# A change to a kernel

A Trainium2 kernel in Tile for eight cores. Each change is traced through the code before it is run; then its result is given, and at the end why.

## The inputs

From the reference program:

~~~python
kernel_name = 'mk_recurrent_d1_jaxref_r4_8e75fa'
~~~

The reference program's inputs, by name, type and shape, before any split over the cores:

~~~text
L0_attn_x: bfloat16 [8, 1024, 256]
L0_attn_Wq: bfloat16 [256, 256]
L0_attn_Wk: bfloat16 [256, 256]
L0_attn_Wv: bfloat16 [256, 256]
L0_attn_Wo: bfloat16 [256, 256]
L0_attn_rel_emb: bfloat16 [32, 16]
L0_ffn_router_weight: bfloat16 [8, 256]
L0_ffn_gate_up_proj: bfloat16 [8, 512, 256]
L0_ffn_down_proj: bfloat16 [8, 256, 256]
~~~

## The kernel

This version passes the check below. Lines that stand in the diff are not repeated here, as marked.

~~~python
import numpy as np
import ml_dtypes
from math import log
import concourse.bass as bass
from concourse import mybir
F32 = mybir.dt.float32
BF = mybir.dt.bfloat16
I32 = mybir.dt.int32
U32 = mybir.dt.uint32
ACT = mybir.ActivationFunctionType
ALU = mybir.AluOpType
AX = mybir.AxisListType
BFN = ml_dtypes.bfloat16
S, D, H, HD, E, F = 1024, 256, 16, 16, 8, 256
NT = S // 128
NSL = 23
RW = 258
MESH = ("core_a", "core_b", "hbm")
GROUP = [list(range(8))]
def input_shard_spec():
    return {
        "L0_attn_x": (MESH, None, None),
        "L0_ffn_gate_up_proj": (MESH, None, None),
        "L0_ffn_down_proj": (MESH, None, None),
    }
def _rope_table():
    inv = 1.0 / 10000.0 ** (np.arange(0, HD, 2, dtype=np.float32) / HD)
    fr = np.outer(np.arange(S, dtype=np.float32), inv)
    emb = np.concatenate([fr, fr], -1)
    blk = np.concatenate([np.cos(emb).T, np.sin(emb).T], 0)
    return np.tile(blk, (4, 1)).astype(np.float32)
def _buckets():
    rp = np.arange(256)
    large = 16 + (np.log(np.maximum(rp.astype(np.float32), 1.0) / np.float32(16)) / np.float32(log(8)) * np.float32(16)).astype(np.int32)
    return np.where(rp < 16, rp, np.minimum(large, 31))
def _bias_onehot():
    b = _buckets()
    o = np.zeros((33, 384), np.float32)
    for j in range(383):
        d = j - 127
        if d < 0:
            o[32, j] = 1.0
        else:
            o[b[d], j] += 1.0
            o[31, j] -= 1.0
    return o
def _dupsum():
    r = np.arange(128)
    return ((r[:, None] // 32 == r[None] // 32) & (r[:, None] % 16 == r[None] % 16)).astype(np.float32)
def _bf_consts():
    i = np.eye(128, dtype=np.float32)
    u = np.triu(np.ones((128, 128), np.float32), 1)
    return np.concatenate([i, i[::-1], _dupsum(), u, np.ones((128, 128), np.float32)], 1).astype(BFN)
def _row_ids():
    t = np.arange(NT)[None, :, None] * 128 + np.arange(128)[:, None, None]
    return (t + 1024 * np.arange(2)[None, None, :]).astype(np.int32)
def _small_consts():
    e = np.arange(8, dtype=np.float32)
    t = np.arange(24, dtype=np.float32)
    return np.tile(np.concatenate([e, t])[None], (128, 1)).astype(np.float32)
def kernel(tc, ins, outs):
    nc = tc.nc
    x = ins["L0_attn_x"]
    out = outs[0]
    c_bf = nc.inline_tensor(_bf_consts(), name="c_bf")
    c_rope = nc.inline_tensor(_rope_table(), name="c_rope")
    c_oh = nc.inline_tensor(_bias_onehot().astype(BFN), name="c_bias_onehot")
    c_rid = nc.inline_tensor(_row_ids().reshape(128, 16), name="c_rid")
    c_sm = nc.inline_tensor(_small_consts(), name="c_small")
# ... lines 70 to 82 stand in the diff
            return t if dt == F32 else t[:].bitcast(BF)
        xb = kp.tile([128, NT, D], BF, name="xb")
        xr = x[0].rearrange("(t p) d -> p t d", p=128)
        cbf = cp.tile([128, 640], BF, name="cbf")
        ident, flip, dup, utri, ones = (cbf[:, i * 128:(i + 1) * 128] for i in range(5))
        wraw = {}
        for nm in ("Wq", "Wk", "Wv", "Wo"):
            wraw[nm] = cp.tile([128, 2, D], BF, name="w_" + nm)
        def loadw(eng, nm):
            eng.dma_start(out=wraw[nm][:], in_=ins["L0_attn_" + nm][:, :].rearrange("(b p) n -> p b n", p=128))
        gu = cp.tile([128, 4, D], BF, name="gu")
        dn = cp.tile([128, 2, F], BF, name="dn")
        rw = cp.tile([E, D], BF, name="rw")
        rope = [cp.tile([128, 512], F32, name="rope%d" % n) for n in range(2)]
        oh = cp.tile([33, 384], BF, name="oh")
        rel = cp.tile([33, H], BF, name="rel")
        sm = cp.tile([128, 32], F32, name="sm")
        rid = cp.tile([128, 16], I32, name="rid")
# ... lines 101 to 141 stand in the diff
            rstd = tp.tile([128, 4], F32, name="rstd%d" % hf, bufs=1)
            for i in range(4):
                nc.vector.bn_stats(st[:, i, :], xb[:, 4 * hf + i, :])
# ... lines 145 to 277 stand in the diff
                for j in range(4):
# ... lines 279 to 391 stand in the diff
            cc.remote_dma_broadcast_einops(yall[:], ymine[:].rearrange("p t d -> p (t d)"), remote_sem=recv, repeat="R p f -> S p R f")
            cc.wait_inc(recv, 16, acquire=[yall[:]])
        nc.sync.dma_start(out=out[:, :, :].rearrange("r (t p) d -> p r t d", p=128), in_=yall[:].rearrange("p r (t d) -> p r t d", t=NT))
~~~

## The check

Each version is built for the chip and then run in the instruction-level simulator with its race detector on. The run must end, and the outputs must be finite and agree with the reference within bounds. A version can fail by a data race, a semaphore race, a deadlock, NaN or inf, wrong values, a read of memory that it has not written, or a refusal by the build. The simulator fills memory that was never written with NaN and refuses most reads of bytes that still belong to an earlier tile. Tile gives a tile its slot at its first write; tiles of one tag take their slots in the order in which the code first writes them, while other ready work may be reordered; a deadlock over slots is found when the kernel is built. The race detector takes semaphore waits and drains, with what follows from them, as order. Queue order serves between TensorE's matmuls and transposes, except in the row-tile case below; on another engine it does not order a compute instruction's write after an earlier compute instruction's read, whatever the distance. It also counts as data races, when nothing orders them, two engines on one PSUM bank and 32-partition quadrant, reads included; two matmuls from different row tiles of one tiling mode into one bank and quadrant; and two Pool instructions in which different Q7 cores both read or both write the same 16 partitions, the cores being counted from each operand's start partition. A wait on an engine's compute instruction covers its earlier compute instructions. Most reads of SBUF or PSUM bytes last written under another tensor's name are refused, padding included.

## Change 1, to the kernel above

~~~diff
--- before.py
+++ after.py
@@ -70,13 +70,15 @@
     eb_dram = nc.dram_tensor("eb_scratch", [16, 384], BF)
     xg_d = nc.dram_tensor("xg_scratch", [NSL * 128, RW], BF)
     y_d = nc.dram_tensor("y_scratch", [2 * S, D], BF)
+    PE, AC, DV, PO, SP = (mybir.EngineType.PE, mybir.EngineType.Activation, mybir.EngineType.DVE, mybir.EngineType.Pool, mybir.EngineType.SP)
     with (
         tc.sbuf_pool(name="const", bufs=1) as cp,
         tc.sbuf_pool(name="keep", bufs=1) as kp,
         tc.sbuf_pool(name="tmp", bufs=2) as tp,
         tc.psum_pool(name="psS", bufs=2) as pS,
-        tc.psum_pool(name="psA", bufs=2) as pA,
-        tc.psum_pool(name="psM", bufs=2) as pM,
+        tc.psum_pool(name="psA", bufs=1) as pA,
+        tc.psum_pool(name="psM", bufs=3) as pM,
+        tc.manual_schedule(engines={PE, AC, DV, PO, SP}),
     ):
         def misc(dt=F32):
             t = pM.tile([128, 512], F32, tag="m")
@@ -101,41 +103,55 @@
         fill = cp.tile([128, RW], BF, name="fill")
         xn = kp.tile([128, NT, 2, RW], BF, name="xn")
         KZ = [[kp.tile([128, 4, 512], BF, name="KZ%d%d" % (g, n)) for n in range(2)] for g in range(4)]
-        nc.vector.memset(rel[:], -30000.0)
-        nc.gpsimd.memset(fill[:], 2.0)
-        nc.sync.dma_start(out=xb[:, 0:4, :], in_=xr[:, 0:4, :])
-        nc.scalar.dma_start(out=cbf[:], in_=c_bf[:, :])
-        nc.scalar.dma_start(out=xb[:, 4:8, :], in_=xr[:, 4:8, :])
-        loadw(nc.sync, "Wq")
-        loadw(nc.scalar, "Wk")
-        nc.sync.dma_start(out=rw[:], in_=ins["L0_ffn_router_weight"][:, :])
-        nc.scalar.dma_start(out=rel[0:32, :], in_=ins["L0_attn_rel_emb"][:, :])
-        nc.sync.dma_start(out=rope[0][:], in_=c_rope[:, 0:512])
-        nc.scalar.dma_start(out=oh[:], in_=c_oh[:, :])
-        nc.scalar.dma_start(out=gu[:], in_=ins["L0_ffn_gate_up_proj"][0].rearrange("(b p) d -> p b d", p=128))
-        nc.sync.dma_start(out=dn[:], in_=ins["L0_ffn_down_proj"][0].rearrange("(b p) d -> p b d", p=128))
-        loadw(nc.scalar, "Wv")
-        nc.sync.dma_start(out=sm[:], in_=c_sm[:, :])
-        nc.scalar.dma_start(out=rid[:], in_=c_rid[:, :])
-        nc.sync.dma_start(out=rope[1][:], in_=c_rope[:, 512:1024])
-        nc.scalar.dma_start(out=xg_d[:, :].rearrange("(s p) d -> p s d", p=128), in_=fill[:].unsqueeze(1).to_broadcast([128, NSL, RW]))
-        loadw(nc.sync, "Wo")
-        for n in range(2):
-            for g in range(4):
-                nc.vector.memset(KZ[g][n][:], 0.0)
-        for t in range(NT):
-            nc.gpsimd.tensor_copy(xn[:, t, :, 256:258].bitcast(I32), rid[:, 2 * t:2 * t + 2].unsqueeze(2))
         xnT = [kp.tile([128, 2, 512], BF, name="xnT%d" % n) for n in range(2)]
+        xnR = [kp.tile([128, 2, 512], BF, name="xnR%d" % n) for n in range(2)]
         QT = [[kp.tile([128, 512], BF, name="QT%d%d" % (g, n)) for n in range(2)] for g in range(4)]
         VA = [kp.tile([128, H, 17], BF, name="VA%d" % t) for t in range(NT)]
         EB = [kp.tile([128, 4, 256], BF, name="EB%d" % g) for g in range(4)]
         wall = kp.tile([128, 8, 1536], BF, name="wall", tag="big")
+        wmine = kp.tile([128, 1536], BF, name="wmine")
         G = [kp.tile([128, D], F32, name="G%d" % t) for t in range(NT)]
         ctx = [kp.tile([128, 2, D], BF, name="ctx%d" % i) for i in range(4)]
         ymine = kp.tile([128, NT, D], BF, name="ymine")
-        mh = tp.tile([128, NT], F32, name="mh", bufs=1)
+        yy = kp.tile([128, 2, NT, D], BF, name="yy")
+        mh = kp.tile([128, NT], F32, name="mh")
+        nc.vector.memset(rel[:], -30000.0)
         nc.gpsimd.memset(mh[:], -0.5)
-        for hf in range(2):
+        nc.gpsimd.memset(fill[:], 2.0)
+        nc.sync.dma_start(out=xb[:, 0:4, :], in_=xr[:, 0:4, :])
+        nc.scalar.dma_start(out=cbf[:], in_=c_bf[:, :])
+        loadw(nc.sync, "Wq")
+        loadw(nc.scalar, "Wk")
+        nc.sync.dma_start(out=rel[0:32, :], in_=ins["L0_attn_rel_emb"][:, :])
+        nc.scalar.dma_start(out=oh[:], in_=c_oh[:, :])
+        nc.scalar.dma_start(out=xb[:, 4:8, :], in_=xr[:, 4:8, :])
+        nc.sync.dma_start(out=rope[0][:], in_=c_rope[:, 0:512])
+        loadw(nc.scalar, "Wv")
+        nc.sync.dma_start(out=rw[:], in_=ins["L0_ffn_router_weight"][:, :])
+        nc.sync.dma_start(out=gu[:], in_=ins["L0_ffn_gate_up_proj"][0].rearrange("(b p) d -> p b d", p=128))
+        nc.sync.dma_start(out=dn[:], in_=ins["L0_ffn_down_proj"][0].rearrange("(b p) d -> p b d", p=128))
+        nc.sync.dma_start(out=sm[:], in_=c_sm[:, :])
+        nc.sync.dma_start(out=rid[:], in_=c_rid[:, :])
+        nc.sync.dma_start(out=xg_d[:, :].rearrange("(s p) d -> p s d", p=128), in_=fill[:].unsqueeze(1).to_broadcast([128, NSL, RW]))
+        nc.vector.memset(KZ[0][0][:], 0.0)
+        nc.vector.memset(KZ[1][0][:], 0.0)
+        nc.gpsimd.memset(KZ[2][0][:].bitcast(F32), 0.0)
+        nc.gpsimd.memset(KZ[3][0][:].bitcast(F32), 0.0)
+        pb = misc()
+        nc.tensor.matmul(pb[0:16, 0:384], lhsT=rel[:], rhs=oh[:], start=True, stop=True)
+        eb0 = tp.tile([16, 384], BF, name="eb0", bufs=1)
+        nc.scalar.activation(eb0[:], pb[0:16, 0:384], ACT.Exp)
+        nc.scalar.dma_start(out=eb_dram[:, :], in_=eb0[:])
+        def padded(nm):
+            wp = cp.tile([128, 2, H, 4, 8], BF, name="p_" + nm)
+            wv = wraw[nm][:].rearrange("p b (h u e) -> p b h u e", h=H, u=2)
+            for b in range(2):
+                nc.gpsimd.tensor_copy(wp[:, b, :, 0:2, :], wv[:, b])
+                nc.gpsimd.tensor_scalar(wp[:, b, :, 2, :], wv[:, b, :, 1, :], -1.0, 0.0, ALU.mult, ALU.add)
+                nc.gpsimd.tensor_copy(wp[:, b, :, 3, :], wv[:, b, :, 0, :])
+            return wp[:].rearrange("p b h u e -> p b (h u e)")
+        lnt = {}
+        def ln_stats(hf):
             st = tp.tile([128, 4, 6], F32, name="st%d" % hf, bufs=1)
             mv = tp.tile([128, 4, 2], F32, name="mv%d" % hf, bufs=1)
             ve = tp.tile([128, 4], F32, name="ve%d" % hf, bufs=1)
@@ -145,133 +161,31 @@
                 nc.vector.bn_aggr(mv[:, i, :], st[:, i, :])
             nc.vector.tensor_scalar(ve[:], mv[:, :, 1], 1e-5, None, ALU.add)
             nc.gpsimd.tensor_tensor(rstd[:], ve[:], mh[:, 0:4], ALU.pow)
+            lnt[hf] = (mv, rstd)
+        def ln_apply(hf):
+            mv, rstd = lnt[hf]
             for i in range(4):
                 t = 4 * hf + i
                 nc.vector.tensor_scalar(xn[:, t, 0, 0:256], xb[:, t, :], mv[:, i, 0:1], rstd[:, i:i + 1], ALU.subtract, ALU.mult)
-                nc.scalar.copy(xn[:, t, 1, 0:256], xn[:, t, 0, 0:256])
             for db in range(2):
                 px = misc(BF)
                 for i in range(4):
                     nc.tensor.transpose(px[:, i * 128:(i + 1) * 128], xn[:, 4 * hf + i, 0, db * 128:(db + 1) * 128], ident)
                 nc.vector.tensor_copy(xnT[hf][:, db, :], px[:, 0:512])
-        prt = misc(BF)
-        rwT = tp.tile([128, 2, E], BF, name="rwT", bufs=1)
-        for b in range(2):
-            nc.tensor.transpose(prt[:, b * 8:b * 8 + 8], rw[:, b * 128:(b + 1) * 128], ident[0:8, 0:8])
-        nc.vector.tensor_copy(rwT[:], prt[:, 0:16].rearrange("p (b e) -> p b e", b=2))
-        plg = misc()
-        for t in range(NT):
-            for b in range(2):
-                nc.tensor.matmul(plg[:, t * 8:t * 8 + 8], lhsT=xnT[t // 4][:, b, (t % 4) * 128:(t % 4) * 128 + 128], rhs=rwT[:, b, :], start=b == 0, stop=b == 1)
-        r1 = lambda shape, dt, nm: tp.tile(shape, dt, name=nm, bufs=1)
-        lg = r1([128, NT, E], F32, "lg")
-        nc.vector.tensor_copy(lg[:], plg[:, 0:64].rearrange("p (t e) -> p t e", t=NT))
-        srt = r1([128, NT, 8], F32, "srt")
-        ix = r1([128, NT, 8], U32, "ix")
-        for t in range(NT):
-            nc.vector.max(srt[:, t, :], lg[:, t, :])
-            nc.vector.max_index(ix[:, t, :], srt[:, t, :], lg[:, t, :])
-        ixf = r1([128, NT, 2], F32, "ixf")
-        nc.vector.tensor_copy(ixf[:], ix[:, :, 0:2])
-        pick = r1([128, NT, 2, E], BF, "pick")
-        nc.vector.tensor_tensor(pick[:].rearrange("p t k e -> p (t k) e"), ixf[:].rearrange("p t k -> p (t k)").unsqueeze(2).to_broadcast([128, 16, 8]),
-                                sm[:, 0:8].unsqueeze(1).to_broadcast([128, 16, 8]), ALU.is_equal)
-        both = r1([128, NT, E], BF, "both")
-        nc.vector.tensor_tensor(both[:], pick[:, :, 0, :], pick[:, :, 1, :], ALU.add)
-        prk = misc()
-        rk = prk[:, 0:72].rearrange("p (t e) -> p t e", e=8)
-        nc.tensor.matmul(rk[:, 0:8, :], lhsT=utri, rhs=both[:], start=True, stop=False, skip_group_check=True)
-        for t in range(NT):
-            nc.tensor.matmul(rk[:, t + 1:9, :], lhsT=ones, rhs=both[:, t, :].unsqueeze(1).to_broadcast([128, 8 - t, E]), start=False, stop=t == NT - 1, skip_group_check=True)
-        ni = r1([128, E], I32, "ni")
-        nc.vector.tensor_scalar(ni[:], rk[:, 8, :], 127.0, None, ALU.add)
-        ns = r1([128, E], I32, "ns")
-        nc.vector.tensor_scalar(ns[:], ni[:], 7, None, ALU.logical_shift_right)
-        nf = r1([128, E], F32, "nf")
-        nc.vector.tensor_copy(nf[:], ns[:])
-        one8 = r1([128, E], F32, "one8")
-        nc.gpsimd.memset(one8[:], 1.0)
-        end = r1([128, E], F32, "end")
-        nc.vector.tensor_tensor_scan(end[:], one8[:], nf[:], 0.0, ALU.mult, ALU.add)
-        beg = r1([128, E], F32, "beg")
-        nc.vector.tensor_tensor(beg[:], end[:], nf[:], ALU.subtract)
-        nc.vector.tensor_scalar(beg[:], beg[:], 128.0, None, ALU.mult)
-        slot = r1([128, NT, E], F32, "slot")
-        nc.vector.tensor_tensor(slot[:], rk[:, 0:8, :], beg[:].unsqueeze(1).to_broadcast([128, NT, E]), ALU.add)
-        sel = r1([128, NT, 2, E], F32, "sel")
-        nc.vector.tensor_tensor(sel[:], pick[:], slot[:].unsqueeze(2).to_broadcast([128, NT, 2, E]), ALU.mult)
-        sid = r1([128, NT, 2], F32, "sid")
-        nc.vector.tensor_reduce(sid[:], sel[:], AX.X, ALU.add)
-        sidx = r1([128, 16], U32, "sidx")
-        nc.vector.tensor_copy(sidx[:], sid[:].rearrange("p t k -> p (t k)"))
-        scat = []
-        for t in range(NT):
-            for k in range(2):
-                i = nc.gpsimd.indirect_dma_start(
-                    out=xg_d[:, :], out_offset=bass.IndirectOffsetOnAxis(ap=sidx[:, 2 * t + k:2 * t + k + 1], axis=0),
-                    in_=xn[:, t, k, :], in_offset=None)
-                for p in scat:
-                    tc.declare_no_dep(i.ins, p.ins, reason="slots are distinct")
-                scat.append(i)
-        cmpt = r1([128, 24, E], F32, "cmpt")
-        nc.vector.tensor_tensor(cmpt[:], end[:].unsqueeze(1).to_broadcast([128, 24, E]), sm[:, 8:32].unsqueeze(2).to_broadcast([128, 24, E]), ALU.is_le)
-        etf = r1([128, 24], F32, "etf")
-        nc.vector.tensor_reduce(etf[:], cmpt[:], AX.X, ALU.add)
-        eti = r1([128, 24], I32, "eti")
-        nc.vector.tensor_scalar(eti[:], etf[:], 7.0, None, ALU.min)
-        dd = r1([128, NT], F32, "dd")
-        nc.vector.tensor_tensor(dd[:], srt[:, :, 1], srt[:, :, 0], ALU.subtract)
-        ee = r1([128, NT], F32, "ee")
-        nc.scalar.activation(ee[:], dd[:], ACT.Exp)
-        wden = r1([128, NT], F32, "wden")
-        nc.vector.tensor_scalar(wden[:], ee[:], 2.0, 2.0, ALU.mult, ALU.add)
-        w1 = kp.tile([128, NT], F32, name="w1")
-        nc.vector.reciprocal(w1[:], wden[:])
-        w2 = kp.tile([128, NT], F32, name="w2")
-        nc.vector.tensor_tensor(w2[:], w1[:], ee[:], ALU.mult)
-        wmine = kp.tile([128, 1536], BF, name="wmine")
-        for db in range(2):
-            pt = misc(BF)
-            for fb in range(4):
-                nc.tensor.transpose(pt[:, fb * 128:(fb + 1) * 128], gu[:, fb, db * 128:(db + 1) * 128], ident)
-            nc.scalar.copy(wmine[:, db * 512:(db + 1) * 512], pt[:, 0:512])
-        pt = misc(BF)
-        for fb in range(2):
-            for hb in range(2):
-                nc.tensor.transpose(pt[:, fb * 256 + hb * 128: fb * 256 + hb * 128 + 128], dn[:, hb, fb * 128:(fb + 1) * 128], ident)
-        nc.scalar.copy(wmine[:, 1024:1536], pt[:, 0:512])
-        with tc.collective(replica_groups=GROUP, shared_outs=[wall[:]], sems=1) as cc:
-            (recv,) = cc.sems
-            cc.remote_dma_broadcast_einops(wall[:], wmine[:], remote_sem=recv, repeat="R p f -> S p R f")
-            cc.wait_inc(recv, 16, acquire=[wall[:]])
-        pb = misc()
-        nc.tensor.matmul(pb[0:16, 0:384], lhsT=rel[:], rhs=oh[:], start=True, stop=True)
-        eb0 = tp.tile([16, 384], BF, name="eb0", bufs=1)
-        nc.scalar.activation(eb0[:], pb[0:16, 0:384], ACT.Exp)
-        nc.sync.dma_start(out=eb_dram[:, :], in_=eb0[:])
-        ebr = tp.tile([128, H, 256], BF, name="ebr", bufs=1)
-        nc.sync.dma_start(out=ebr[:], in_=bass.AP(eb_dram, 0, [[1, 128], [384, 16], [1, 256]]))
-        def padded(nm):
-            wp = cp.tile([128, 2, H, 4, 8], BF, name="p_" + nm)
-            wv = wraw[nm][:].rearrange("p b (h u e) -> p b h u e", h=H, u=2)
-            for b in range(2):
-                nc.gpsimd.tensor_copy(wp[:, b, :, 0:2, :], wv[:, b])
-                nc.gpsimd.tensor_scalar(wp[:, b, :, 2, :], wv[:, b, :, 1, :], -1.0, 0.0, ALU.mult, ALU.add)
-                nc.gpsimd.tensor_copy(wp[:, b, :, 3, :], wv[:, b, :, 0, :])
-            return wp[:].rearrange("p b h u e -> p b (h u e)")
-        wqp, wkp = padded("Wq"), padded("Wk")
-        for t in range(NT):
-            nc.gpsimd.memset(VA[t][:, :, 16:17], 1.0)
+            for db in range(2):
+                nc.gpsimd.tensor_copy(xnR[hf][:, db, :].rearrange("p (t q) -> p t q", t=4), rev(xnT[hf][:, db, :]))
+        def rev(ap):
+            return bass.AP(ap.tensor, ap.offset + 127, [list(ap.ap[0]), [128, 4], [-1, 128]])
         def qk(g, n):
             pq = misc()
             for b in range(2):
                 nc.tensor.matmul(pq[:], lhsT=wqp[:, b, g * 128:(g + 1) * 128], rhs=xnT[n][:, b, :], start=b == 0, stop=b == 1)
+            pk = misc()
+            for b in range(2):
+                nc.tensor.matmul(pk[:], lhsT=wkp[:, b, g * 128:(g + 1) * 128], rhs=rev(xnT[n][:, b, :]), start=b == 0, stop=b == 1)
+            ka = tp.tile([128, 512], BF, name="ka")
+            nc.vector.tensor_tensor(ka[:].rearrange("p (t q) -> p t q", t=4), pk[:].rearrange("p (t q) -> p t q", t=4), rev(rope[n][:]), ALU.mult)
             nc.vector.scalar_tensor_tensor(QT[g][n][:], pq[:], 0.25, rope[n][:], ALU.mult, ALU.mult)
-            pk = misc()
-            for b in range(2):
-                nc.tensor.matmul(pk[:], lhsT=wkp[:, b, g * 128:(g + 1) * 128], rhs=xnT[n][:, b, :], start=b == 0, stop=b == 1)
-            ka = tp.tile([128, 512], BF, name="ka")
-            nc.vector.tensor_tensor(ka[:], pk[:], rope[n][:], ALU.mult)
             pd = misc()
             nc.tensor.matmul(pd[:], lhsT=dup, rhs=ka[:], start=True, stop=True)
             if (g, n) == (0, 0):
@@ -279,113 +193,372 @@
                     (nc.scalar.copy if j < 2 else nc.vector.tensor_copy)(KZ[g][n][32 * j:32 * j + 32, j, :], pd[32 * j:32 * j + 32, :])
             else:
                 kd = tp.tile([128, 512], BF, name="kd")
-                nc.scalar.copy(kd[:], pd[:])
+                (nc.scalar.copy if n == 0 else nc.vector.tensor_copy)(kd[:], pd[:])
                 for j in range(4):
                     nc.sync.dma_start(out=KZ[g][n][32 * j:32 * j + 32, j, :], in_=kd[32 * j:32 * j + 32, :])
         def vproj(t):
             pv = misc()
             for b in range(2):
-                nc.tensor.matmul(pv[:, 0:256], lhsT=xnT[t // 4][:, b, (t % 4) * 128:(t % 4) * 128 + 128], rhs=wraw["Wv"][:, b, :], start=b == 0, stop=b == 1)
-            nc.scalar.copy(VA[t][:, :, 0:16], pv[:, 0:256].rearrange("p (h e) -> p h e", h=H))
-        for n in range(2):
-            for g in range(4):
-                qk(g, n)
-                vproj(4 * n + g)
-                if n == 0:
-                    for h in range(0, 4, 2):
-                        pe = misc()
-                        nc.tensor.matmul(pe[:], lhsT=flip, rhs=ebr[:, 4 * g + h:4 * g + h + 2, :].rearrange("p h c -> p (h c)"), start=True, stop=True)
-                        nc.vector.tensor_copy(EB[g][:, h:h + 2, :].rearrange("p h c -> p (h c)"), pe[:])
-        yscat = []
-        with tc.high_priority(offset=0):
-            for pr in range(12):
-                nn = min(2, NSL - 2 * pr)
-                xgs = tp.tile([128, 2, RW], BF, tag="xgs", bufs=3)
-                nc.sync.dma_start(out=xgs[:, 0:nn, :], in_=xg_d[256 * pr:256 * pr + 128 * nn, :].rearrange("(s p) d -> p s d", p=128))
-                pt = misc(BF)
-                for i in range(nn):
-                    for db in range(2):
-                        nc.tensor.transpose(pt[:, (2 * i + db) * 128:(2 * i + db) * 128 + 128], xgs[:, i, db * 128:(db + 1) * 128], ident)
-                xgT = tp.tile([128, 4, 128], BF, tag="xgT", bufs=2)
-                nc.vector.tensor_copy(xgT[:, 0:2 * nn, :], pt[:, 0:256 * nn].rearrange("p (i q) -> p i q", q=128))
-                py = misc()
-                ysb = tp.tile([128, 2, D], BF, tag="ysb", bufs=3)
-                for i in range(nn):
-                    ti = 2 * pr + i
-                    wst = tp.tile([128, 1536], BF, tag="wst", bufs=3)
-                    er = nc.sync.value_load(eti[0:1, ti:ti + 1], min_val=0, max_val=7)
-                    nc.sync.dma_start(out=wst[:], in_=wall[:, bass.ds(er, 1), :].rearrange("p o f -> p (o f)"))
-                    pg = misc()
-                    for fb in range(4):
-                        for b in range(2):
-                            nc.tensor.matmul(pg[:, fb * 128:(fb + 1) * 128], lhsT=wst[:, b * 512 + fb * 128: b * 512 + fb * 128 + 128], rhs=xgT[:, 2 * i + b, :], start=b == 0, stop=b == 1)
-                    th = tp.tile([128, 256], BF, tag="th", bufs=2)
-                    nc.scalar.activation(th[:], pg[:, 0:256], ACT.Tanh, scale=0.5)
-                    ga = tp.tile([128, 256], F32, tag="ga", bufs=2)
-                    nc.vector.scalar_tensor_tensor(ga[:], th[:], 1.0, pg[:, 0:256], ALU.add, ALU.mult)
-                    hT = tp.tile([128, 2, 128], BF, tag="hT", bufs=2)
-                    nc.vector.tensor_tensor(hT[:].rearrange("p b q -> p (b q)"), ga[:], pg[:, 256:512], ALU.mult)
-                    for fb in range(2):
-                        nc.tensor.matmul(py[:, 256 * i:256 * i + 256], lhsT=hT[:, fb, :], rhs=wst[:, 1024 + fb * 256:1024 + fb * 256 + 256], start=fb == 0, stop=fb == 1)
-                nc.vector.tensor_copy(ysb[:, 0:nn, :], py[:, 0:256 * nn].rearrange("p (i d) -> p i d", i=nn))
-                for i in range(nn):
-                    w = nc.gpsimd.indirect_dma_start(
-                        out=y_d[:, :], out_offset=bass.IndirectOffsetOnAxis(ap=xgs[:, i, 256:258].bitcast(U32), axis=0),
-                        in_=ysb[:, i, :], in_offset=None, bounds_check=2 * S - 1, oob_is_err=False)
-                    for p in yscat:
-                        tc.declare_no_dep(w.ins, p.ins, reason="rows are distinct")
-                    yscat.append(w)
-            yy = kp.tile([128, 2, NT, D], BF, name="yy")
-            for k in range(2):
-                nc.sync.dma_start(out=yy[:, k], in_=y_d[k * S:(k + 1) * S, :].rearrange("(t p) d -> p t d", p=128))
-            for t in range(NT):
-                z1 = tp.tile([128, D], F32, tag="z1")
-                nc.vector.tensor_scalar(z1[:], yy[:, 0, t, :], w1[:, t:t + 1], None, ALU.mult)
-                z = tp.tile([128, D], F32, tag="z")
-                nc.vector.scalar_tensor_tensor(z[:], yy[:, 1, t, :], w2[:, t:t + 1], z1[:], ALU.mult, ALU.add)
-                tz = tp.tile([128, D], F32, tag="tz")
-                nc.scalar.activation(tz[:], z[:], ACT.Tanh, scale=0.5)
-                nc.vector.scalar_tensor_tensor(G[t][:], tz[:], 1.0, z[:], ALU.add, ALU.mult)
-        for qb in range(4):
-            for g in range(4):
-                acc = pA.tile([128, 2, 4, 17], F32, tag="acc")
-                first = True
-                for kt in range(2 * qb + 2):
-                    q0 = max(kt * 128, qb * 256)
-                    w = qb * 256 + 256 - q0
-                    c0 = q0 - kt * 128
-                    s = pS.tile([128, 4, 256], F32, tag="s")
-                    qo = q0 % 512
-                    for j in range(4):
-                        nc.tensor.matmul(s[:, j, 0:w], lhsT=KZ[g][kt // 4][:, j, (kt % 4) * 128:(kt % 4) * 128 + 128], rhs=QT[g][qb // 2][:, qo:qo + w], start=True, stop=True)
-                    P = tp.tile([128, 4, 256], BF, tag="P", bufs=6)
-                    nc.scalar.activation(P[:, :, 0:w], s[:, :, 0:w], ACT.Exp)
-                    if c0 < 256:
-                        nw = min(256 - c0, w)
-                        nc.vector.tensor_tensor(P[:, :, 0:nw], P[:, :, 0:nw], EB[g][:, :, c0:c0 + nw], ALU.mult)
-                    for qt in range(2):
-                        qa = qb * 256 + qt * 128
-                        if qa < q0:
-                            continue
-                        for j in range(4):
-                            nc.tensor.matmul(acc[:, qt, j, :], lhsT=P[:, j, qa - q0: qa - q0 + 128], rhs=VA[kt][:, 4 * g + j, :], start=first, stop=(kt == qb * 2 + qt), skip_group_check=True)
-                            first = False
+                nc.tensor.matmul(pv[:, 0:256], lhsT=xnR[t // 4][:, b, (t % 4) * 128:(t % 4) * 128 + 128], rhs=wraw["Wv"][:, b, :], start=b == 0, stop=b == 1)
+            (nc.scalar.copy if t < 4 else nc.vector.tensor_copy)(VA[t][:, :, 0:16], pv[:, 0:256].rearrange("p (h e) -> p h e", h=H))
+        S_, A_ = {}, {}
+        units = [(qb, g, kt) for g in range(4) for qb in (0, 1) for kt in range(2 * qb + 2)]
+        units += [(qb, g, kt) for qb in (2, 3) for g in range(4) for kt in range(2 * qb + 2)]
+        def geo(u):
+            qb, g, kt = u
+            q0 = max(kt * 128, qb * 256)
+            return q0, qb * 256 + 256 - q0, q0 - kt * 128
+        def scores(i):
+            qb, g, kt = units[i]
+            q0, w, c0 = geo(units[i])
+            s = pS.tile([128, 4, 256], F32, tag="s")
+            qo = q0 % 512
+            for j in range(4):
+                nc.tensor.matmul(s[:, j, 0:w], lhsT=KZ[g][kt // 4][:, j, (kt % 4) * 128:(kt % 4) * 128 + 128], rhs=QT[g][qb // 2][:, qo:qo + w], start=True, stop=True)
+            S_[i] = s
+        def expo(i):
+            qb, g, kt = units[i]
+            q0, w, c0 = geo(units[i])
+            P = tp.tile([128, 4, 256], BF, tag="P", bufs=4)
+            s = S_[i]
+            nc.scalar.activation(P[:, :, 0:w], s[:, :, 0:w], ACT.Exp)
+            if c0 < 256:
+                nw = min(256 - c0, w)
+                nc.vector.tensor_tensor(P[:, :, 0:nw], P[:, :, 0:nw], EB[g][:, :, c0:c0 + nw], ALU.mult)
+            S_[i] = P
+        def values(i):
+            qb, g, kt = units[i]
+            q0, w, c0 = geo(units[i])
+            P = S_.pop(i)
+            if kt == 0:
+                A_[qb, g] = pA.tile([128, 2, 4, 17], F32, tag="acc", name="acc")
+            acc = A_[qb, g]
+            first = kt == 0
+            for qt in range(2):
+                qa = qb * 256 + qt * 128
+                if qa < q0:
+                    continue
+                for j in range(4):
+                    nc.tensor.matmul(acc[:, qt, j, :], lhsT=P[:, j, qa - q0: qa - q0 + 128], rhs=VA[kt][:, 4 * g + j, :], start=first, stop=(kt == qb * 2 + qt), skip_group_check=True)
+                    first = False
+            if kt == 2 * qb + 1:
                 rec = tp.tile([128, 2, 4], F32, tag="rec")
                 nc.vector.reciprocal(rec[:], acc[:, :, :, 16])
                 nc.vector.tensor_tensor(ctx[qb][:, :, 64 * g:64 * g + 64].rearrange("p t (j e) -> p t j e", j=4), acc[:, :, :, 0:16], rec[:].unsqueeze(3).to_broadcast([128, 2, 4, 16]), ALU.mult)
-            for qt in range(2):
-                t = qb * 2 + qt
-                pcb = misc(BF)
+        def final(t):
+            qb, qt = t // 2, t % 2
+            pcb = misc(BF)
+            for b in range(2):
+                nc.tensor.transpose(pcb[:, b * 128:(b + 1) * 128], ctx[qb][:, qt, b * 128:(b + 1) * 128], ident)
+            cT = tp.tile([128, 2, 128], BF, tag="cT")
+            nc.vector.tensor_copy(cT[:], pcb[:, 0:256].rearrange("p (b q) -> p b q", b=2))
+            yield
+            ps = misc()
+            for b in range(2):
+                nc.tensor.matmul(ps[:, 0:256], lhsT=cT[:, b, :], rhs=wraw["Wo"][:, b, :], start=b == 0, stop=b == 1)
+            sg = tp.tile([128, 256], F32, tag="sgf")
+            nc.vector.scalar_tensor_tensor(sg[:], ps[:, 0:256], 0.5, G[t][:], ALU.mult, ALU.mult)
+            nc.gpsimd.tensor_tensor(ymine[:, t, :], sg[:], xb[:, t, :], ALU.add)
+            yield
+        def wtrans():
+            for db in range(2):
+                pt = misc(BF)
+                for fb in range(4):
+                    nc.tensor.transpose(pt[:, fb * 128:(fb + 1) * 128], gu[:, fb, db * 128:(db + 1) * 128], ident)
+                nc.scalar.copy(wmine[:, db * 512:(db + 1) * 512], pt[:, 0:512])
+            pt = misc(BF)
+            for fb in range(2):
+                for hb in range(2):
+                    nc.tensor.transpose(pt[:, fb * 256 + hb * 128: fb * 256 + hb * 128 + 128], dn[:, hb, fb * 128:(fb + 1) * 128], ident)
+            nc.scalar.copy(wmine[:, 1024:1536], pt[:, 0:512])
+        r1 = lambda shape, dt, nm: tp.tile(shape, dt, name=nm, bufs=1)
+        sidx = r1([128, 16], U32, "sidx")
+        eti = r1([128, 24], I32, "eti")
+        w1 = kp.tile([128, NT], F32, name="w1")
+        w2 = kp.tile([128, NT], F32, name="w2")
+        sm_one = kp.tile([128, E], F32, name="sm_one")
+        nc.gpsimd.memset(sm_one[:], 1.0)
+        def router():
+            prt = misc(BF)
+            rwT = tp.tile([128, 2, E], BF, name="rwT", bufs=1)
+            for b in range(2):
+                nc.tensor.transpose(prt[:, b * 8:b * 8 + 8], rw[:, b * 128:(b + 1) * 128], ident[0:8, 0:8])
+            nc.vector.tensor_copy(rwT[:], prt[:, 0:16].rearrange("p (b e) -> p b e", b=2))
+            plg = misc()
+            for t in range(NT):
                 for b in range(2):
-                    nc.tensor.transpose(pcb[:, b * 128:(b + 1) * 128], ctx[qb][:, qt, b * 128:(b + 1) * 128], ident)
-                cT = tp.tile([128, 2, 128], BF, tag="cT")
-                nc.vector.tensor_copy(cT[:], pcb[:, 0:256].rearrange("p (b q) -> p b q", b=2))
-                ps = misc()
+                    nc.tensor.matmul(plg[:, t * 8:t * 8 + 8], lhsT=xnT[t // 4][:, b, (t % 4) * 128:(t % 4) * 128 + 128], rhs=rwT[:, b, :], start=b == 0, stop=b == 1)
+            lg = r1([128, NT, E], F32, "lg")
+            nc.vector.tensor_copy(lg[:], plg[:, 0:64].rearrange("p (t e) -> p t e", t=NT))
+            srt = r1([128, NT, 8], F32, "srt")
+            ix = r1([128, NT, 8], U32, "ix")
+            for t in range(NT):
+                nc.vector.max(srt[:, t, :], lg[:, t, :])
+                nc.vector.max_index(ix[:, t, :], srt[:, t, :], lg[:, t, :])
+            yield
+            ixf = r1([128, NT, 2], F32, "ixf")
+            nc.vector.tensor_copy(ixf[:], ix[:, :, 0:2])
+            pick = r1([128, NT, 2, E], BF, "pick")
+            nc.vector.tensor_tensor(pick[:].rearrange("p t k e -> p (t k) e"), ixf[:].rearrange("p t k -> p (t k)").unsqueeze(2).to_broadcast([128, 16, 8]),
+                                    sm[:, 0:8].unsqueeze(1).to_broadcast([128, 16, 8]), ALU.is_equal)
+            both = r1([128, NT, E], BF, "both")
+            nc.vector.tensor_tensor(both[:], pick[:, :, 0, :], pick[:, :, 1, :], ALU.add)
+            yield
+            prk = misc()
+            rk = prk[:, 0:72].rearrange("p (t e) -> p t e", e=8)
+            nc.tensor.matmul(rk[:, 0:8, :], lhsT=utri, rhs=both[:], start=True, stop=False, skip_group_check=True)
+            for t in range(NT):
+                nc.tensor.matmul(rk[:, t + 1:9, :], lhsT=ones, rhs=both[:, t, :].unsqueeze(1).to_broadcast([128, 8 - t, E]), start=False, stop=t == NT - 1, skip_group_check=True)
+            yield
+            ni = r1([128, E], I32, "ni")
+            nc.vector.tensor_scalar(ni[:], rk[:, 8, :], 127.0, None, ALU.add)
+            ns = r1([128, E], I32, "ns")
+            nc.vector.tensor_scalar(ns[:], ni[:], 7, None, ALU.logical_shift_right)
+            nf = r1([128, E], F32, "nf")
+            nc.vector.tensor_copy(nf[:], ns[:])
+            end = r1([128, E], F32, "end")
+            nc.vector.tensor_tensor_scan(end[:], sm_one[:], nf[:], 0.0, ALU.mult, ALU.add)
+            beg = r1([128, E], F32, "beg")
+            nc.vector.tensor_tensor(beg[:], end[:], nf[:], ALU.subtract)
+            nc.vector.tensor_scalar(beg[:], beg[:], 128.0, None, ALU.mult)
+            slot = r1([128, NT, E], F32, "slot")
+            nc.vector.tensor_tensor(slot[:], rk[:, 0:8, :], beg[:].unsqueeze(1).to_broadcast([128, NT, E]), ALU.add)
+            sel = r1([128, NT, 2, E], F32, "sel")
+            nc.vector.tensor_tensor(sel[:], pick[:], slot[:].unsqueeze(2).to_broadcast([128, NT, 2, E]), ALU.mult)
+            sid = r1([128, NT, 2], F32, "sid")
+            nc.vector.tensor_reduce(sid[:], sel[:], AX.X, ALU.add)
+            nc.vector.tensor_copy(sidx[:], sid[:].rearrange("p t k -> p (t k)"))
+            yield
+            cmpt = r1([128, 24, E], F32, "cmpt")
+            nc.vector.tensor_tensor(cmpt[:], end[:].unsqueeze(1).to_broadcast([128, 24, E]), sm[:, 8:32].unsqueeze(2).to_broadcast([128, 24, E]), ALU.is_le)
+            etf = r1([128, 24], F32, "etf")
+            nc.vector.tensor_reduce(etf[:], cmpt[:], AX.X, ALU.add)
+            nc.vector.tensor_scalar(eti[:], etf[:], 7.0, None, ALU.min)
+            dd = r1([128, NT], F32, "dd")
+            nc.vector.tensor_tensor(dd[:], srt[:, :, 1], srt[:, :, 0], ALU.subtract)
+            ee = r1([128, NT], F32, "ee")
+            nc.scalar.activation(ee[:], dd[:], ACT.Exp)
+            wden = r1([128, NT], F32, "wden")
+            nc.vector.tensor_scalar(wden[:], ee[:], 2.0, 2.0, ALU.mult, ALU.add)
+            nc.vector.reciprocal(w1[:], wden[:])
+            nc.vector.tensor_tensor(w2[:], w1[:], ee[:], ALU.mult)
+        def scatter():
+            scat = []
+            for t in range(NT):
+                for k in range(2):
+                    i = nc.gpsimd.indirect_dma_start(
+                        out=xg_d[:, :], out_offset=bass.IndirectOffsetOnAxis(ap=sidx[:, 2 * t + k:2 * t + k + 1], axis=0),
+                        in_=xn[:, t, k, :], in_offset=None)
+                    for p in scat:
+                        tc.declare_no_dep(i.ins, p.ins, reason="slots are distinct")
+                    scat.append(i)
+        xgs_, wst_, xgT_, pg_, hT_, py_ = {}, {}, {}, {}, {}, {}
+        def moe_load(ti):
+            if ti >= NSL:
+                return
+            if ti % 2 == 0:
+                nn = min(2, NSL - ti)
+                xgs = tp.tile([128, 2, RW], BF, tag="xgs", bufs=4)
+                nc.sync.dma_start(out=xgs[:, 0:nn, :], in_=xg_d[128 * ti:128 * ti + 128 * nn, :].rearrange("(s p) d -> p s d", p=128))
+                xgs_[ti // 2] = xgs
+            wst = tp.tile([128, 1536], BF, tag="wst", bufs=4)
+            er = nc.sync.value_load(eti[0:1, ti:ti + 1], min_val=0, max_val=7)
+            nc.sync.dma_start(out=wst[:], in_=wall[:, bass.ds(er, 1), :].rearrange("p o f -> p (o f)"))
+            wst_[ti] = wst
+        def moe_xt(ti):
+            if ti >= NSL:
+                return
+            pt = misc(BF)
+            for db in range(2):
+                nc.tensor.transpose(pt[:, db * 128:db * 128 + 128], xgs_[ti // 2][:, ti % 2, db * 128:(db + 1) * 128], ident)
+            xgT = tp.tile([128, 2, 128], BF, tag="xgT", bufs=2)
+            nc.vector.tensor_copy(xgT[:], pt[:, 0:256].rearrange("p (i q) -> p i q", q=128))
+            xgT_[ti] = xgT
+        def moe_gu(ti):
+            pg = misc()
+            wst, xgT = wst_[ti], xgT_.pop(ti)
+            for fb in range(4):
                 for b in range(2):
-                    nc.tensor.matmul(ps[:, 0:256], lhsT=cT[:, b, :], rhs=wraw["Wo"][:, b, :], start=b == 0, stop=b == 1)
-                sg = tp.tile([128, 256], F32, tag="sgf")
-                nc.vector.scalar_tensor_tensor(sg[:], ps[:, 0:256], 0.5, G[t][:], ALU.mult, ALU.mult)
-                nc.gpsimd.tensor_tensor(ymine[:, t, :], sg[:], xb[:, t, :], ALU.add)
+                    nc.tensor.matmul(pg[:, fb * 128:(fb + 1) * 128], lhsT=wst[:, b * 512 + fb * 128: b * 512 + fb * 128 + 128], rhs=xgT[:, b, :], start=b == 0, stop=b == 1)
+            th = tp.tile([128, 256], BF, tag="th", bufs=2)
+            nc.scalar.activation(th[:], pg[:, 0:256], ACT.Tanh, scale=0.5)
+            pg_[ti] = (pg, th)
+        def moe_act(ti):
+            pg, th = pg_.pop(ti)
+            ga = tp.tile([128, 256], F32, tag="ga", bufs=2)
+            nc.vector.scalar_tensor_tensor(ga[:], th[:], 1.0, pg[:, 0:256], ALU.add, ALU.mult)
+            hT = tp.tile([128, 2, 128], BF, tag="hT", bufs=2)
+            nc.vector.tensor_tensor(hT[:].rearrange("p b q -> p (b q)"), ga[:], pg[:, 256:512], ALU.mult)
+            hT_[ti] = hT
+        yscat = []
+        def moe_down(ti):
+            py = misc()
+            hT, wst = hT_.pop(ti), wst_.pop(ti)
+            for fb in range(2):
+                nc.tensor.matmul(py[:, 0:256], lhsT=hT[:, fb, :], rhs=wst[:, 1024 + fb * 256:1024 + fb * 256 + 256], start=fb == 0, stop=fb == 1)
+            py_[ti] = py
+        def moe_out(ti):
+            ysb = tp.tile([128, D], BF, tag="ysb", bufs=4)
+            nc.vector.tensor_copy(ysb[:], py_.pop(ti)[:, 0:256])
+            w = nc.gpsimd.indirect_dma_start(
+                out=y_d[:, :], out_offset=bass.IndirectOffsetOnAxis(ap=xgs_[ti // 2][:, ti % 2, 256:258].bitcast(U32), axis=0),
+                in_=ysb[:], in_offset=None, bounds_check=2 * S - 1, oob_is_err=False)
+            for p in yscat:
+                tc.declare_no_dep(w.ins, p.ins, reason="rows are distinct")
+            yscat.append(w)
+        def moe():
+            for k in range(2):
+                moe_load(k)
+            moe_xt(0)
+            yield
+            for s_ in range(NSL + 2):
+                moe_load(s_ + 2)
+                if s_ >= 1 and s_ - 1 < NSL:
+                    moe_act(s_ - 1)
+                if s_ < NSL:
+                    moe_gu(s_)
+                yield
+                if s_ >= 1 and s_ - 1 < NSL:
+                    moe_down(s_ - 1)
+                moe_xt(s_ + 1)
+                yield
+                if s_ >= 1 and s_ - 1 < NSL:
+                    moe_out(s_ - 1)
+            for k in range(2):
+                nc.sync.dma_start(out=yy[:, k], in_=y_d[k * S:(k + 1) * S, :].rearrange("(t p) d -> p t d", p=128))
+        z_ = {}
+        def mix(t):
+            z1 = tp.tile([128, D], F32, tag="z1")
+            nc.vector.tensor_scalar(z1[:], yy[:, 0, t, :], w1[:, t:t + 1], None, ALU.mult)
+            z = tp.tile([128, D], F32, tag="z")
+            nc.vector.scalar_tensor_tensor(z[:], yy[:, 1, t, :], w2[:, t:t + 1], z1[:], ALU.mult, ALU.add)
+            tz = tp.tile([128, D], F32, tag="tz")
+            nc.scalar.activation(tz[:], z[:], ACT.Tanh, scale=0.5)
+            z_[t] = (z, tz)
+        def mix2(t):
+            z, tz = z_.pop(t)
+            nc.vector.scalar_tensor_tensor(G[t][:], tz[:], 1.0, z[:], ALU.add, ALU.mult)
+        wqp = padded("Wq")
+        ln_stats(0)
+        wkp = padded("Wk")
+        for g in range(4):
+            nc.sync.dma_start(out=EB[g][:], in_=bass.AP(eb_dram, 384 * 4 * g, [[1, 128], [384, 4], [1, 256]]))
+        nc.sync.dma_start(out=rope[1][:], in_=c_rope[:, 512:1024])
+        loadw(nc.sync, "Wo")
+        for t in range(NT):
+            nc.gpsimd.memset(VA[t][:, :, 16:17], 1.0)
+        ln_apply(0)
+        qk(0, 0)
+        vproj(0)
+        vproj(1)
+        ln_stats(1)
+        def early():
+            vproj(2)
+            vproj(3)
+            yield
+            qk(1, 0)
+            yield
+            ln_apply(1)
+            yield
+            rt = router()
+            next(rt)
+            for t in range(NT):
+                nc.gpsimd.tensor_copy(xn[:, t, 1, 0:256], xn[:, t, 0, 0:256])
+                nc.gpsimd.tensor_copy(xn[:, t, :, 256:258].bitcast(I32), rid[:, 2 * t:2 * t + 2].unsqueeze(2))
+            for g in range(4):
+                nc.gpsimd.memset(KZ[g][1][:].bitcast(F32), 0.0)
+            yield
+            next(rt)
+            yield
+            next(rt)
+            yield
+            next(rt)
+            yield
+            for _ in rt:
+                pass
+            yield
+            qk(2, 0)
+            yield
+            wtrans()
+            yield
+            with tc.collective(replica_groups=GROUP, shared_outs=[wall[:]], sems=1) as cc:
+                (recv,) = cc.sems
+                cc.remote_dma_broadcast_einops(wall[:], wmine[:], remote_sem=recv, repeat="R p f -> S p R f")
+                scatter()
+                cc.wait_inc(recv, 16, acquire=[wall[:]])
+            yield
+            qk(3, 0)
+            yield
+            for g in range(4):
+                qk(g, 1)
+                yield
+                vproj(4 + g)
+                yield
+        scores(0)
+        N = len(units)
+        EARLY_AT = {i: 1 for i in range(24)}
+        moeg = moe()
+        MOE0 = 30
+        mixes = iter([(f, t) for t in range(NT) for f in (mix, mix2)])
+        fins = None
+        done = False
+        def pull(gen):
+            try:
+                next(gen)
+                return True
+            except StopIteration:
+                return False
+        eg = early()
+        mixed = 0
+        tails = [final(t) for t in range(6)]
+        for i in range(N):
+            if i + 1 < N:
+                scores(i + 1)
+            expo(i)
+            for _ in range(EARLY_AT.get(i, 0)):
+                pull(eg)
+            if i == 23:
+                while pull(eg):
+                    pass
+            if i >= MOE0:
+                if not done:
+                    for _ in range(2 if i % 3 else 1):
+                        if not done:
+                            done = not pull(moeg)
+                            if done:
+                                mixed = i + 4
+                elif i >= mixed:
+                    k = i - mixed
+                    if k < NT:
+                        mix(k)
+                    if 1 <= k <= NT:
+                        mix2(k - 1)
+                    if k > NT and tails:
+                        if not pull(tails[0]):
+                            tails.pop(0)
+                            if tails:
+                                pull(tails[0])
+            if i >= 1:
+                values(i - 1)
+        print("mixed at unit", mixed, "tails left", len(tails))
+        values(N - 1)
+        if not done:
+            while pull(moeg):
+                pass
+            mixed = N
+        for k in range(N - mixed, NT + 1):
+            if k < NT:
+                mix(k)
+            if k >= 1:
+                mix2(k - 1)
+        tails += [final(6), final(7)]
+        prev = None
+        for q in tails:
+            pull(q)
+            if prev is not None:
+                pull(prev)
+            prev = q
+        pull(prev)
         yall = kp.tile([128, 8, NT * D], BF, name="yall", tag="big")
         with tc.collective(replica_groups=GROUP, shared_outs=[yall[:]], sems=1) as cc:
             (recv,) = cc.sems
~~~

### Trace

1. Hunks in order. (a) Pools: psA goes from 2 to 1 buffer, psM from 2 to 3, and `tc.manual_schedule(engines={PE, AC, DV, PO, SP})` is entered. (b) The load order changes. `xnR` is new, and `wmine`, `yy` and `mh` are declared early in keep. KZ memsets are split over engines, the rel-bias matmul moves forward, and layer norm is split into `ln_stats`/`ln_apply`. (c) `rev` is new; K is computed from reversed tokens; EB is loaded straight from `eb_dram`; `ebr` and the flip matmuls go. (d) Attention becomes `scores`/`expo`/`values` over `units`. Router, MoE and final become generators, and scatter and mix functions, interleaved by a driver loop. P has 4 buffers, wst 4, xgs 4, ysb 4.

2. PSUM space. `s` is 4*256*4 = 4096 bytes, so 2 banks; 2 buffers take 4. `acc` is 2*4*17*4 = 544 bytes, 1 bank. `m` takes 3 banks. The sum is 8 of 8, which fits.

3. SBUF. `xnR` adds 4 KiB, wst 3 KiB and xgs about 1 KiB. `ebr` (8 KiB), two P buffers (4 KiB) and half of xgT and of ysb go. Total use shrinks, so space closes.

4. Does the key reversal agree in all four places? `rev` starts at offset+127 with `[128, 4], [-1, 128]`, so column 128t+p reads token 128t+127-p. K uses `rhs=rev(xnT[n][:, b, :])`, and its rope factor is `rev(rope[n][:])`. V uses `xnR`, written by `nc.gpsimd.tensor_copy(xnR[hf]..., rev(xnT[hf][:, db, :]))`. EB[p, c] is now eb[p+c]. With key 127-p and query offset c, d = c-127+p, and the table index is d+127 = c+p. All agree. The largest index is 127+255 = 382, below 384. For d < 0, row 32 supplies -30000 and exp gives 0, so the causal mask survives.

5. Is each `rev` operand legal? PE and Pool take partitions from dim 0, and `list(ap.ap[0])` keeps it. Later dims are element steps within the row, between 0 and 511. The `ka` operands are all rearranged to [128, 4, 128], with one PSUM input only. The K matmul pairs a 3-D rhs with `pk[:]` in 2-D; both hold 512 elements in the same order. The Trainium skill does not say that the shapes must match, and no printed line shows a builder check. This stays a residual doubt.

6. Names used before definition: `ln_apply` calls `rev`, defined below it, but the first call `ln_apply(0)` comes later. `wqp` and `wkp` are assigned before `qk(0, 0)`.

7. Early generator timing. There is one pull per unit for i = 0..23. Yields: i=0 vproj 2,3; i=1 qk(1,0); i=2 ln_apply(1); i=3 router start; i=4..7 router; i=8 qk(2,0); i=9 wtrans; i=10 collective; i=11 qk(3,0); i=12..19 qk(g,1) and vproj(4+g). Units for g=1 start at 6, g=2 at 12, g=3 at 18. `scores(6)` runs at i=5, `scores(12)` at i=11 and `scores(18)` at i=17, each after its qk. `scores(24)` for qb=2 runs at i=23, where everything is present. VA[2] is first read by unit 4, written at i=0. No read precedes its writer.

8. Router bytes for the scatter. `xn[:, t, 1, 0:256]` and the row ids are now written by Pool at i=3; `sidx` is written at i=6. `scatter()` at i=10 reads both. `xg_d` is wholly filled by the sync DMA of `fill`, whose 2.0 pattern gives out-of-bounds row ids, skipped by `oob_is_err=False`. `sm_one` is memset before `router` is pulled.

9. Can manual order deadlock over `m`? In `qk`, pq, pk and pd make three, and pk and pq are read by DVE before pd is written. In the router, `prk` lives across a yield, but only the early generator allocates misc then, and it is inside the router. In MoE iteration s: act(s-1) frees pg(s-1); gu(s) takes pg; down(s-1) takes py; xt(s+1) takes pt, making three live. pt is freed by the xgT copy, py by out(s-1), pg by act(s). No allocation needs a release written later.

10. Other tags. At moe_load(s+2), wst for s-1, s, s+1 are live plus the new one: four of four, because down(s-2) came in iteration s-1. xgs has at most three pairs live. `s`: scores(i+1) is allocated while s(i) is live and s(i-1) has been read by expo(i-1). `acc` with one buffer: the next kt==0 comes after the reciprocal and ctx product of the former group in code. P holds at most two. All close in program order.

11. MoE driver. There are 1+2*25 = 51 yields, so pull 52 ends it. Units 30..59 give 50 pulls, i=60 one, i=61 the last; `mixed` = 65. mix runs at 65..72, and mix2(7) at 73. Units 74..79 pull tails: final(0) at 74, 75; final(1) at 76, 77; final(2) at 78, 79. ctx[2] is complete after unit 47. The closing loop `range(15, 9)` is empty. Then final(2) is exhausted harmlessly, final(3)..final(7) are staggered by one, and `pull(prev)` ends final(7). Every ymine tile is written. z and tz have two live at most.

12. The last MoE tile ti=22: nn = 1, and only `xgs[:, 0]` is read. moe_out(22) runs at s_=23; `yy` loads follow at the end of s_=24, after all scatters in code.

13. Could engines collide on a bank? Tanh reads pg on ACT; DVE's first read of that pg takes `th`, so it follows the Tanh. In KZ(0,0) ACT reads pd partitions 0-63 and DVE 64-127, which are different quadrants; the Trainium skill's PSUM page states that those may be accessed together.

14. Collectives. wall is the first tenant of `big`; yall takes the slot after the last wst load in code. The first collective now has scatter() between broadcast and wait. The scatter touches xg_d, xn and sidx, not wall or recv, and every core runs the same order. How the ready signal is placed under manual scheduling is not printed.

15. Weighing: nothing printed fails. The riskiest new access is the reversed read of `xnT`, `xnR` and `rope` through a hand-built pattern, closed by `[list(ap.ap[0]), [128, 4], [-1, 128]]` staying in its row and by EB's c+p index. The residue is a builder objection to the 3-D matmul operand, or ordering in the collective. The forecast is that the version should pass.

Verdict before the run: it passes the check (chance of passing: 77 in 100).

### Result

The version passed the check.

## Why change 1 passed

A near version deadlocked:

~~~text
concourse.bass_interp.DeadlockException: Deadlock detected!
Tile cT_2920 (needed by I-2921, InstTensorCopy from kernel.py::254) is waiting for a slot of tag 'cT' (without tag= or offset=, a tile's tag is its name) of pool 'tmp' (bufs=2); all of that tag's slots are held by cT_2910, cT_2915.
Tile t_2932 (needed by I-2933, InstMatmult from kernel.py::258) is waiting for a slot of tag 'm' of pool 'psM' (bufs=3); all of that tag's slots are held by t_2917, t_2922, t_2927.
If the tiles on a line above must be live at the same time, raise bufs= for their tag or give some of them another tag.
[cut]
~~~

From that version to this one:

~~~diff
--- before.py
+++ after.py
@@ -553,8 +553,11 @@
                 mix2(k - 1)
         tails += [final(6), final(7)]
-        while tails:
-            for q in list(tails):
-                if not pull(q):
-                    tails.remove(q)
+        prev = None
+        for q in tails:
+            pull(q)
+            if prev is not None:
+                pull(prev)
+            prev = q
+        pull(prev)
         yall = kp.tile([128, 8, NT * D], BF, name="yall", tag="big")
         with tc.collective(replica_groups=GROUP, shared_outs=[yall[:]], sems=1) as cc:
~~~

The easiest place to break is the tail of the driver. Tiles of one tag are first written in the order of the code, and `final(t)` is split by a yield between its `cT` copy and the `Wo` matmul that reads `cT`. By recount the MoE generator ends at i=61 and `mixed` is 65. After the loop final(2) has only to return, while final(3) to final(7) have not started.

The near version pulled every tail once per round, so five first halves were written before any second half. The message shows `cT` with bufs=2 held by cT_2910 and cT_2915, while a copy needs cT_2920. It also shows a matmul's t_2932 waiting for `m`, held by t_2917, t_2922 and t_2927. Likely these are the `pcb` tiles of final(5) to final(7), whose copies wait for `cT`, and t_2932 is final(3)'s `ps`, whose matmul would free cT_2910. That is a cycle.

In this version `pull(q)` followed by `pull(prev)` writes final(t)'s first half and then final(t-1)'s second half. At most two `cT` tiles are live, and one `pcb` with one `ps` fits in three `m` slots. The deciding rule, from the message, is that live tiles of a tag must fit its bufs.

On a chip. No chip run of this version is shown, and a pass in the simulator leaves that open.

The trace in hindsight. Step 11 decided it: "final(3)..final(7) are staggered by one" is the right order. It never counted `cT`, and step 10's list of tags leaves that tag out, so the reason the stagger matters was missed; two live of two is the count. Step 3 is false in "half of xgT and of ysb": ysb goes from three tiles of 1024 bytes to four of 512, 3072 to 2048, a third; the total still shrinks. Step 15 is false in naming `xnR` among the reversed reads: `rev` is applied only to `xnT` and `rope`, and `vproj` reads `xnR` in plain order. The pass settles step 5's doubt about the matmul operand shapes for the build, and step 14's doubt about the ready signal for the simulated run. Both steps had left these to unprinted builder behaviour.

To carry over. When generators are interleaved by hand under a manual schedule, count for every tag the tiles whose last reader is written after the next first write, the drain loop at the end included, add the tile about to be written, and compare with bufs.
